# A change to a kernel

A Trainium2 kernel in Tile for eight cores. Each change is traced through the code before it is run; then its result is given, and at the end why.

## The inputs

From the reference program:

~~~python
kernel_name = 'mk_adaln_ffn_d1_seqx_r2_a36507'
~~~

The reference program's inputs, by name, type and shape, before any split over the cores:

~~~text
x: bfloat16 [4, 1024, 1024]
fside_BxSxS_0: bfloat16 [4, 1024, 1024]
cond_512: bfloat16 [4, 256]
L0_cond_w: bfloat16 [1024]
L0_cond_u: bfloat16 [1024]
L0_ffn_weight: bfloat16 [1024, 1024]
L0_ffn_bias: bfloat16 [1024]
~~~

## The kernel

This version passes the check below.

~~~python
from concourse import mybir, bass
from concourse.libnrt import PhysicalAddress, logical_to_physical_core_id, get_dma_mask_from_physical
from concourse.masks import make_identity
AF = mybir.ActivationFunctionType
OP = mybir.AluOpType
AX = mybir.AxisListType
ET = mybir.EngineType
BF = mybir.dt.bfloat16
F32 = mybir.dt.float32
CORES = ("core_a", "core_b", "hbm")
NB = 4
ORDER = """
Ta0 c1 va0 Tb0 kca0 kcb0 cw cpe c2 eka0 cs ce vb0 ekva0 T1 cu
c3 wred sl0 id0a0 wsg ekb0 c4 wd euk0 id0b0 sd0a0 wpe1 ekvb0 id10 wcp1 wpe0
sd0b0 v1 in00 eukvo0 wcp0 sd10 c5 kc1 in10 xb10 wbc T2 sn00 ek1 cde0 eukve0
ekm1 cdo0 euk1 v2 id01 sn10 lne0 ekv1 X0 lno0 X1 kc2 id11 rqe0 cne0 ek2
sd01 eukvo1 cno0 sd11 rqo0 in01 eukve1 in11 nme0 tabS nmo0 xb12 cde1 a2a0 sig0 cdo1
sn01 X2 xb01 sig1 id02 sn11 X3 sl2 xb02 g00 id12 g10 sig2 xb00 f0a0 sd02
f0b0 sig3 ekv2 f1a0 o00 tabE f1b0 snd00 lne1 sd12 cne1 rqe1 o10 xb11 lno1 in02
snd10 in12 nme1 euk2 cno1 eukve2 T3 sn02 rqo1 cde2 nmo1 v3 a2a1 sn12 lne2 cdo2
rqe2 eukvo2 kc3 lno2 cne2 g01 rqo2 cno2 nme2 ek3 nmo2 f0a1 g11 a2a2 id03 sl3
f0b1 ekv3 f1a1 sd03 euk3 o01 id13 in03 snd01 f1b1 sd13 eukve3 in13 o11 cde3 g02
sn03 cdo3 g12 lne3 lno3 f0a2 sn13 snd11 rqo3 f0b2 rqe3 eukvo3 cne3 o02 cno3 nme3
snd02 f1a2 nmo3 a2a3 f1b2 xb03 o12 g03 g13 snd12 f0a3 xb13 f0b3 o03 f1a3 snd03
f1b3 o13 snd13
""".split()
GATE = 'VGGV'
WCOPY = 'S'
EKV_POOL = '123'
EUK = 'dass'
C4 = 'G'
WRED = 'S'
WSG = 'V'
E30 = 10686474581524.463
def input_shard_spec():
    return {
        "x": (None, CORES, None),
        "fside_BxSxS_0": (None, None, CORES),
        "L0_cond_w": (CORES,),
        "L0_cond_u": (CORES,),
        "L0_ffn_weight": (CORES, None),
    }
def kernel(tc, ins, outs):
    nc = tc.nc
    V, S, G, T, SP = nc.vector, nc.scalar, nc.gpsimd, nc.tensor, nc.sync
    x, kv, cond = ins["x"], ins["fside_BxSxS_0"], ins["cond_512"]
    w, u = ins["L0_cond_w"], ins["L0_cond_u"]
    wt, bias = ins["L0_ffn_weight"], ins["L0_ffn_bias"]
    out = outs[0]
    groups = [list(range(8))]
    with (
        tc.sbuf_pool(name="const", bufs=1) as cp,
        tc.sbuf_pool(name="work", bufs=2) as wp,
        tc.psum_pool(name="ptr", bufs=2) as ptr,
        tc.psum_pool(name="pu", bufs=2) as pu,
        tc.psum_pool(name="pf", bufs=2) as pf,
        tc.psum_pool(name="po", bufs=2) as po,
    ):
        wall = cp.tile([128, 8, 1024], BF, name="wall")
        arecv = [cp.tile([128, 8, 128], BF, name=f"arecv{b}") for b in range(NB)]
        orecv = [cp.tile([128, 7, 1024], BF, name=f"orecv{b}") for b in range(NB)]
        kload0 = [cp.tile([128, 4, 128], BF, name=f"kload0{h}") for h in range(2)]
        kload = [None] + [cp.tile([128, 8, 128], BF, name=f"kload{b}") for b in range(1, NB)]
        xrow = [cp.tile([128, 1024], BF, name=f"xrow{b}") for b in range(NB)]
        wsb = cp.tile([128, 1024], BF, name="wsb")
        condr = cp.tile([NB, 256], BF, name="condr")
        wu = cp.tile([128, 2], BF, name="wu")
        biasb = cp.tile([128, 1024], BF, name="biasb")
        def load_k0(h):
            SP.dma_start(out=kload0[h][:], in_=kv[0, h * 512 : (h + 1) * 512].rearrange("(p j) c -> p j c", j=4))
        def load_k(b):
            SP.dma_start(out=kload[b][:], in_=kv[b].rearrange("(p j) c -> p j c", j=8))
        with tc.manual_schedule(engines={ET.SP}):
            load_k0(0)
            SP.dma_start(out=condr[:], in_=cond[:, :])
            load_k0(1)
            SP.dma_start(out=wu[:, 0:1], in_=w[:].rearrange("(c o) -> c o", o=1))
            SP.dma_start(out=wu[:, 1:2], in_=u[:].rearrange("(c o) -> c o", o=1))
            load_k(1)
            SP.dma_start(out=wsb[:], in_=wt[:, :])
            for b in range(NB):
                SP.dma_start(out=xrow[b][:], in_=x[b])
            SP.dma_start(out=biasb[:], in_=bias[:].rearrange("(o f) -> o f", o=1).broadcast_to([128, 1024]))
            load_k(2)
            load_k(3)
        pid = SP.partition_id()
        ident = cp.tile([128, 128], BF, name="ident")
        make_identity(nc, ident[:])
        def small(name, n=NB, p=128):
            return cp.tile([p, n], F32, name=name)
        ones, sums, sdiag = small("ones", 128, NB), small("sums", 1, NB), small("sdiag", NB, NB)
        tf, dec, dec2, fac, lnfac, cap = (small(n) for n in ("tf", "dec", "dec2", "fac", "lnfac", "cap"))
        slackb, uf, eu, kcap, e1, tiny, thirty, lnhalf, asum, al2 = (
            small(n, 1) for n in ("slackb", "uf", "eu", "kcap", "e1", "tiny", "thirty", "lnhalf", "asum", "al2")
        )
        diag = cp.tile([128, NB, 128], BF, name="diag")
        sgn = cp.tile([128, 1024], BF, name="sgn")
        wdiag = cp.tile([128, 128], BF, name="wdiag")
        wmine = cp.tile([128, 1024], BF, name="wmine")
        sig = [cp.tile([128, 8, 128], BF, name=f"sig{b}") for b in range(NB)]
        dummy = cp.tile([128, 512], BF, name="dummy")
        xb = [cp.tile([128, 1024], F32, name=f"xb{b}") for b in range(NB)]
        st = [dict() for _ in range(NB)]
        g = {}
        ops = {}
        with (
            tc.collective(
                replica_groups=groups,
                shared_outs=[wall[:]] + [t[:] for t in arecv] + [t[:] for t in orecv],
                sems=1 + 3 * NB,
            ) as cc,
            tc.manual_schedule(engines={ET.Activation, ET.PE, ET.DVE, ET.Pool, ET.SP}),
        ):
            sw, sa, so = cc.sems[0], cc.sems[1 : 1 + NB], cc.sems[1 + NB :]
            def warm(n):
                ps = po.tile([128, 512], F32, name="pout")
                for _ in range(n):
                    T.matmul(ps[:], dummy[:, 0:128], dummy[:], start=True, stop=True)
            def c1():
                V.tensor_reduce(sums[:], condr[:], AX.X, OP.add)
                V.tensor_scalar(sdiag[:], ident[0:NB, 0:NB], sums[:, 0:1], None, OP.mult)
            def cpe():
                g["pc"] = pu.tile([128, NB], F32, name="pc", tag="u")
                T.matmul(g["pc"][:], ones[:], sdiag[:], start=True, stop=True)
            def cw():
                S.activation(e1[:], wu[:, 0:1], AF.Exp)
                S.activation(e1[:], e1[:], AF.Exp, scale=-1.0, bias=lnhalf[:, 0:1])
            def c2():
                V.tensor_scalar(tf[:], g["pc"][:], -1.0, 80.0, OP.mult, OP.min)
            def ce():
                S.activation(tf[:], tf[:], AF.Exp)
            def c3():
                V.tensor_scalar(tf[:], tf[:], 1.0, None, OP.add)
                V.reciprocal(tf[:], tf[:])
                V.tensor_scalar(dec[:], tf[:], 1.0, e1[:, 0:1], OP.add, OP.mult)
                V.tensor_scalar(diag[:, 0, :], ident[:], dec[:, 0:1], None, OP.mult)
                V.tensor_tensor(dec2[:], dec[:], dec[:], OP.mult)
            def cs():
                V.tensor_copy(uf[:], wu[:, 1:2])
                V.tensor_scalar(slackb[:], uf[:], -1.0, 30.0, OP.mult, OP.add)
                V.tensor_scalar(kcap[:], slackb[:], 30.0, 88.0, OP.max, OP.min)
            def cu():
                S.activation(eu[:], uf[:], AF.Exp)
            def c4():
                eng = G if C4 == "G" else V
                eng.tensor_scalar(fac[:], tf[:], 0.2, 0.8, OP.mult, OP.add)
                eng.tensor_scalar(cap[:], fac[:], 1e8, None, OP.mult)
                for b in range(1, NB):
                    eng.tensor_scalar(diag[:, b, :], ident[:], dec[:, b : b + 1], None, OP.mult)
            def c5():
                S.activation(lnfac[:], fac[:], AF.Ln)
            def wred():
                if WRED == "S":
                    S.activation(wmine[:], wsb[:], AF.Abs, accum_out=asum[:, 0:1])
                else:
                    V.tensor_reduce(asum[:], wsb[:], AX.X, OP.add, apply_absolute_value=True)
            def wsg():
                (G if WSG == "G" else V).tensor_scalar(sgn[:], wsb[:], 0.0, 0.5, OP.is_ge, OP.subtract)
            def wd():
                V.tensor_scalar(al2[:], asum[:], 2.0 / 1024.0, None, OP.mult)
                V.tensor_scalar(wdiag[:], ident[:], al2[:, 0:1], None, OP.mult)
            def wpe(h):
                g[h] = po.tile([128, 512], F32, name="pout")
                for i in range(4):
                    cb = h * 4 + i
                    T.matmul(g[h][:, i * 128 : (i + 1) * 128], sgn[:, cb * 128 : (cb + 1) * 128], wdiag[:], start=True, stop=True)
            def wcp(h):
                cols = slice(h * 512, (h + 1) * 512)
                if WCOPY == "S":
                    S.activation(wmine[:, cols], g[h][:], AF.Copy)
                else:
                    V.tensor_copy(wmine[:, cols], g[h][:])
            def wbc():
                inc = cc.remote_dma_broadcast_einops(wall[:], wmine[:], remote_sem=sw, repeat="R p f -> S p R f")
                cc.wait_inc(sw, inc, acquire=[wall[:]])
            def sig_t(b):
                pt = ptr.tile([128, 8, 128], BF, name="pt")
                for j in range(8):
                    T.transpose(pt[:, j, :], xrow[b][:, j * 128 : (j + 1) * 128], ident[:])
                st[b]["sigt"] = pt
            def sigmoid(b):
                S.activation(sig[b][:], st[b]["sigt"][:], AF.Sigmoid)
            def tiles0():
                st[0]["pt"] = ptr.tile([128, 2, 2, 2, 128], BF, name="pt")
                for n, bufs in (("v", 3), ("kc", 2), ("E", 2), ("ekv", 2)):
                    st[0][n] = wp.tile([128, 2, 512], BF, name=n, bufs=bufs)
                st[0]["ek"] = st[0]["E"]
            def half(n, h, split=False):
                t = st[0][n][:, :, 256 * h : 256 * h + 256]
                return t.rearrange("c e (p j) -> c e j p", j=2) if split else t
            def t0(h):
                if h == 0:
                    tiles0()
                for j in range(4):
                    T.transpose(st[0]["pt"][:, h, j % 2, j // 2, :], kload0[h][:, j, :], ident[:])
            def kc0(h):
                V.tensor_scalar(half("kc", h, True), st[0]["pt"][:, h], 30.0, None, OP.min)
            def v0(h):
                S.activation(half("v", h, True), st[0]["pt"][:, h], AF.Copy)
            def ek0(h):
                S.activation(half("ek", h), half("kc", h), AF.Exp)
            def ekv0(h):
                V.tensor_tensor(half("ekv", h), half("ek", h), half("v", h), OP.mult)
            def id00(h):
                ek = st[0]["ek"]
                if h == 0:
                    st[0]["ud0"] = pu.tile([128, 512], F32, name="up", tag="u")
                up = st[0]["ud0"]
                T.matmul(up[:, 256 * h : 256 * h + 256], ident[:], ek[:, 0, 256 * h : 256 * h + 256], start=True, stop=False)
                lo = 1 if h == 0 else 256
                T.matmul(up[:, lo : 256 * h + 256], diag[:, 0, :], ek[:, 1, lo - 1 : 256 * h + 255], start=False, stop=True)
            def sd00(h):
                a2 = dec2[:, 0:1].broadcast_to([128, 256])
                if h == 0:
                    st[0]["rd0"] = wp.tile([128, 512], BF, name="rd0")
                res = st[0]["rd0"]
                cols = slice(256 * h, 256 * h + 256)
                V.tensor_tensor_scan(
                    res[:, cols], a2, st[0]["ud0"][:, cols], 0.0 if h == 0 else res[:, 255:256], OP.mult, OP.add
                )
            def front_t(b):
                pt = ptr.tile([128, 2, 4, 128], BF, name="pt")
                for j in range(8):
                    T.transpose(pt[:, j % 2, j // 2, :], kload[b][:, j, :], ident[:])
                st[b]["pt"] = pt
            def front_v(b):
                v = wp.tile([128, 2, 512], BF, name="v", bufs=3)
                S.activation(v[:].rearrange("c e (p j) -> c e j p", j=4), st[b]["pt"][:], AF.Copy)
                st[b]["v"] = v
            def front_kc(b):
                st[b]["kc"] = wp.tile([128, 2, 512], BF, name="kc")
                V.tensor_scalar(st[b]["kc"][:], st[b]["v"][:], kcap[:, 0:1] if EUK[b] == "a" else 30.0, None, OP.min)
            def front_ek(b):
                st[b]["ek"] = st[b]["E"] = wp.tile([128, 2, 512], BF, name="E")
                S.activation(st[b]["ek"][:], st[b]["kc"][:], AF.Exp)
            def front_ekm(b):
                st[b]["ek"] = wp.tile([128, 2, 512], BF, name="ekm")
                V.tensor_scalar(st[b]["ek"][:], st[b]["E"][:], E30, None, OP.min)
            def front_ekv(b):
                st[b]["ekv"] = wp.tile([128, 2, 512], BF, name="ekv")
                eng = G if str(b) in EKV_POOL else V
                eng.tensor_tensor(st[b]["ekv"][:], st[b]["ek"][:], st[b]["v"][:], OP.mult)
            def front_sl(b):
                st[b]["sl"] = wp.tile([128, 2, 512], F32, name="slack")
                if EUK[b] == "d":
                    V.tensor_scalar(st[b]["sl"][:], st[b]["v"][:], uf[:, 0:1], 30.0, OP.add, OP.min)
                else:
                    S.activation(st[b]["sl"][:], st[b]["v"][:], AF.Relu, scale=-1.0, bias=slackb[:, 0:1])
            def front_euk(b):
                st[b]["euk"] = wp.tile([128, 2, 512], BF, name="euk")
                if EUK[b] == "a":
                    V.tensor_scalar(st[b]["euk"][:], st[b]["E"][:], eu[:, 0:1], E30, OP.mult, OP.min)
                elif EUK[b] == "d":
                    S.activation(st[b]["euk"][:], st[b]["sl"][:], AF.Exp)
                else:
                    S.activation(st[b]["euk"][:], st[b]["sl"][:], AF.Exp, scale=-1.0, bias=thirty[:, 0:1])
            def front_eukv(b, e):
                if "eukv" not in st[b]:
                    st[b]["eukv"] = wp.tile([128, 2, 512], BF, name="eukv")
                G.tensor_tensor(st[b]["eukv"][:, e, :], st[b]["euk"][:, e, :], st[b]["v"][:, e, :], OP.mult)
            SRC = {"d": "ek", "n": "ekv"}
            def inject(b, nm, back):
                d, src = diag[:, b, :], st[b][SRC[nm]]
                up = pu.tile([128, 512], F32, name="up", tag="u")
                if not back:
                    T.matmul(up[:], ident[:], src[:, 0, :], start=True, stop=False)
                    T.matmul(up[:, 1:512], d, src[:, 1, 0:511], start=False, stop=True)
                else:
                    T.matmul(up[:], ident[:], src[:, 1, :], start=True, stop=False)
                    T.matmul(up[:, 0:511], d, src[:, 0, 1:512], start=False, stop=True)
                st[b][f"u{nm}{back}"] = up
            def scan(b, nm, back):
                a2 = dec2[:, b : b + 1].broadcast_to([128, 512])
                up = st[b][f"u{nm}{back}"]
                res = wp.tile([128, 512], BF, name=f"r{nm}{back}")
                if not back:
                    V.tensor_tensor_scan(res[:], a2, up[:], 0.0, OP.mult, OP.add)
                else:
                    V.tensor_tensor_scan(res[:, ::-1], a2, up[:, ::-1], 0.0, OP.mult, OP.add)
                st[b][f"r{nm}{back}"] = res
            def combine(b, nm, e):
                d, ctr = diag[:, b, :], st[b]["euk" if nm == "d" else "eukv"]
                fe, bo = st[b][f"r{nm}0"], st[b][f"r{nm}1"]
                ps = pf.tile([128, 512], F32, name="ps", tag="f")
                T.matmul(ps[:], ident[:], ctr[:, e, :], start=True, stop=False)
                T.matmul(ps[:], d if e else ident[:], fe[:], start=False, stop=False)
                T.matmul(ps[:], ident[:] if e else d, bo[:], start=False, stop=True)
                st[b][f"c{nm}{e}"] = ps
            def ln(b, e):
                st[b][f"ln{e}"] = wp.tile([128, 512], F32, name=f"ln{e}")
                S.activation(st[b][f"ln{e}"][:], st[b][f"cd{e}"][:], AF.Ln, bias=tiny[:, 0:1])
            def rq(b, e):
                st[b][f"rq{e}"] = wp.tile([128, 512], BF, name=f"rq{e}")
                S.activation(st[b][f"rq{e}"][:], st[b][f"ln{e}"][:], AF.Exp, scale=-1.0, bias=lnfac[:, b : b + 1])
            def num(b, e):
                if "at" not in st[b]:
                    st[b]["at"] = wp.tile([128, 8, 128], BF, name="at")
                atv = st[b]["at"][:].rearrange("c s q -> c (s q)").rearrange("c (m e) -> c e m", e=2)
                V.scalar_tensor_tensor(atv[:, e, :], st[b][f"rq{e}"][:], cap[:, b : b + 1], st[b][f"cn{e}"][:], OP.min, OP.mult)
            def a2a(b):
                inc = cc.remote_dma_broadcast_einops(arecv[b][:], st[b]["at"][:], remote_sem=sa[b], rearrange="R p S q -> S p R q")
                cc.wait_inc(sa[b], inc, acquire=[arecv[b][:]])
            def xbias(b, h):
                cols = slice(h * 512, (h + 1) * 512)
                G.tensor_tensor(xb[b][:, cols], xrow[b][:, cols], biasb[:, cols], OP.add)
            def gate(b, h):
                if "am" not in st[b]:
                    st[b]["am"] = wp.tile([128, 8, 128], BF, name="am")
                blk = slice(4 * h, 4 * h + 4)
                eng = V if GATE[b] == "V" else G
                eng.tensor_tensor(st[b]["am"][:, blk, :], arecv[b][:, blk, :], sig[b][:, blk, :], OP.mult)
            def ffn(b, h, part):
                if part == 0:
                    st[b][f"po{h}"] = po.tile([128, 512], F32, name="pout")
                for r in range(4 * part, 4 * part + 4):
                    T.matmul(
                        st[b][f"po{h}"][:],
                        st[b]["am"][:, r, :],
                        wall[:, 4 * h : 4 * h + 4, r * 128 : (r + 1) * 128],
                        start=r == 0,
                        stop=r == 7,
                    )
            def ffn_out(b, h):
                if "ob" not in st[b]:
                    st[b]["ob"] = wp.tile([128, 1024], BF, name="ob")
                cols = slice(h * 512, (h + 1) * 512)
                V.tensor_tensor(st[b]["ob"][:, cols], st[b][f"po{h}"][:], xb[b][:, cols], OP.add)
            def send(b, h):
                sem, cols, ob = so[2 * b + h], slice(h * 512, (h + 1) * 512), st[b]["ob"]
                for arm in tc.SwitchCoreId([ET.Pool], n=128):
                    rank = arm.logical % 8
                    base = arm.logical - rank
                    node = arm.node_id_4
                    if rank == 0:
                        n = 0
                        for k in range(1, 8):
                            src = logical_to_physical_core_id(base + k, node)
                            n += bin(get_dma_mask_from_physical(src, arm.pa.phys)).count("1")
                        cc.wait_entry_barrier(synchronizes=[])
                        cc.wait_inc(sem, n, acquire=[orecv[b][:, :, cols]])
                    else:
                        dst = PhysicalAddress.from_phys(logical_to_physical_core_id(base, node), node_id=node)
                        cc.remote_dma(
                            orecv[b][:, rank - 1, cols],
                            ob[:, cols],
                            remote_sem=sem,
                            pid=dst.pnc,
                            routing_id=dst.rid,
                            dma_engine_mask=get_dma_mask_from_physical(arm.pa.phys, dst.phys),
                        )
                ov = out[b].rearrange("(r q) o -> q r o", q=128)
                with tc.If(pid == 0):
                    SP.dma_start(out=ov[:, 0, cols], in_=ob[:, cols])
                    SP.dma_start(out=ov[:, 1:8, cols], in_=orecv[b][:, :, cols])
            for f in (c1, cpe, cw, c2, ce, c3, cs, cu, c4, c5, wred, wsg, wd, wbc):
                ops[f.__name__] = f
            ops["tabS"] = lambda: S.preload_act_table_set("sigmoid_and_others")
            ops["tabE"] = lambda: S.preload_act_table_set("natural_log_exp_and_others")
            def add(name, f, *args):
                ops[name] = lambda: f(*args)
            for h in range(2):
                add(f"wpe{h}", wpe, h)
                add(f"wcp{h}", wcp, h)
                for nm, f in (("T", t0), ("kc", kc0), ("v", v0), ("ek", ek0), ("ekv", ekv0), ("id0", id00), ("sd0", sd00)):
                    add(f"{nm}{'ab'[h]}0", f, h)
            for b in range(NB):
                for nm, f in (
                    ("T", front_t), ("v", front_v), ("kc", front_kc), ("ek", front_ek), ("ekv", front_ekv),
                    ("ekm", front_ekm), ("sl", front_sl), ("euk", front_euk), ("X", sig_t), ("sig", sigmoid), ("a2a", a2a),
                ):
                    add(f"{nm}{b}", f, b)
                for h in range(2):
                    e = "eo"[h]
                    for nm in "dn":
                        add(f"i{nm}{h}{b}", inject, b, nm, h)
                        add(f"s{nm}{h}{b}", scan, b, nm, h)
                        add(f"c{nm}{e}{b}", combine, b, nm, h)
                    for nm, f in (("eukv", front_eukv), ("ln", ln), ("rq", rq), ("nm", num)):
                        add(f"{nm}{e}{b}", f, b, h)
                    for nm, f in (("g", gate), ("xb", xbias), ("o", ffn_out), ("snd", send)):
                        add(f"{nm}{h}{b}", f, b, h)
                    add(f"f{h}a{b}", ffn, b, h, 0)
                    add(f"f{h}b{b}", ffn, b, h, 1)
            S.preload_act_table_set("natural_log_exp_and_others")
            V.memset(dummy[:], 0.0)
            V.memset(lnhalf[:], -0.6931471805599453)
            V.memset(tiny[:], 1e-19)
            V.memset(thirty[:], 30.0)
            V.memset(ones[:], 1.0)
            warm(7)
            for name in ORDER:
                ops[name]()
~~~

## The check

Each version is built for the chip and then run in the instruction-level simulator with its race detector on. The run must end, and the outputs must be finite and agree with the reference within bounds. A version can fail by a data race, a semaphore race, a deadlock, NaN or inf, wrong values, a read of memory that it has not written, or a refusal by the build. The simulator fills memory that was never written with NaN and refuses most reads of bytes that still belong to an earlier tile. Tile gives a tile its slot at its first write; tiles of one tag take their slots in the order in which the code first writes them, while other ready work may be reordered; a deadlock over slots is found when the kernel is built. The race detector takes semaphore waits and drains, with what follows from them, as order. Queue order serves between TensorE's matmuls and transposes, except in the row-tile case below; on another engine it does not order a compute instruction's write after an earlier compute instruction's read, whatever the distance. It also counts as data races, when nothing orders them, two engines on one PSUM bank and 32-partition quadrant, reads included; two matmuls from different row tiles of one tiling mode into one bank and quadrant; and two Pool instructions in which different Q7 cores both read or both write the same 16 partitions, the cores being counted from each operand's start partition. A wait on an engine's compute instruction covers its earlier compute instructions. Most reads of SBUF or PSUM bytes last written under another tensor's name are refused, padding included.

## Change 1, to the kernel above

~~~diff
--- before.py
+++ after.py
@@ -10,24 +10,25 @@
 CORES = ("core_a", "core_b", "hbm")
 NB = 4
 ORDER = """
-Ta0 c1 va0 Tb0 kca0 kcb0 cw cpe c2 eka0 cs ce vb0 ekva0 T1 cu
-c3 wred sl0 id0a0 wsg ekb0 c4 wd euk0 id0b0 sd0a0 wpe1 ekvb0 id10 wcp1 wpe0
-sd0b0 v1 in00 eukvo0 wcp0 sd10 c5 kc1 in10 xb10 wbc T2 sn00 ek1 cde0 eukve0
-ekm1 cdo0 euk1 v2 id01 sn10 lne0 ekv1 X0 lno0 X1 kc2 id11 rqe0 cne0 ek2
-sd01 eukvo1 cno0 sd11 rqo0 in01 eukve1 in11 nme0 tabS nmo0 xb12 cde1 a2a0 sig0 cdo1
-sn01 X2 xb01 sig1 id02 sn11 X3 sl2 xb02 g00 id12 g10 sig2 xb00 f0a0 sd02
-f0b0 sig3 ekv2 f1a0 o00 tabE f1b0 snd00 lne1 sd12 cne1 rqe1 o10 xb11 lno1 in02
-snd10 in12 nme1 euk2 cno1 eukve2 T3 sn02 rqo1 cde2 nmo1 v3 a2a1 sn12 lne2 cdo2
-rqe2 eukvo2 kc3 lno2 cne2 g01 rqo2 cno2 nme2 ek3 nmo2 f0a1 g11 a2a2 id03 sl3
-f0b1 ekv3 f1a1 sd03 euk3 o01 id13 in03 snd01 f1b1 sd13 eukve3 in13 o11 cde3 g02
-sn03 cdo3 g12 lne3 lno3 f0a2 sn13 snd11 rqo3 f0b2 rqe3 eukvo3 cne3 o02 cno3 nme3
-snd02 f1a2 nmo3 a2a3 f1b2 xb03 o12 g03 g13 snd12 f0a3 xb13 f0b3 o03 f1a3 snd03
-f1b3 o13 snd13
+Ta0 c1 cpe kca0 cw cs Tb0 c2 eka0 ce va0 kcb0 vb0 c3 ekb0 T1
+wsg id0a0 v1 sl0 id0b0 sd0a0 wred kc1 X0 ekva0 c4 euk0 id10 ekvb0 wd X1
+wpe0 sd0b0 c5 ek1 in00 wpe1 cu sd10 c7 xb02 ekm1 c6 wcp1 cde0 sn00 wcp0
+eukve0 wbc in10 lne0 sn10 cdo0 rqe0 eukvo0 id01 lno0 euk1 id11 ekv1 rqo0 sd01 cne0
+tabS cno0 sd11 xb10 in01 sig0 nmo0 in11 X2 xb00 nme0 sig1 a2a0 X3 sig2 sn01
+xb01 T2 sig3 g10 eukvo1 g00 cde1 v2 cdo1 kc2 xb13 f0a0 tabE sn11 eukve1 aek2
+f0b0 xb11 ek2 f1a0 o00 id02 lne1 snd00 sd02 f1b0 lno1 rqe1 o10 cne1 ekv2 rqo1
+nme1 cno1 nmo1 sl2 T3 snd10 a2a1 id12 euk2 in02 eukve2 in12 sd12 v3 kc3 cde2
+aek3 g01 cdo2 sn02 ek3 g11 f0a1 sn12 id03 lne2 id13 eukvo2 f0b1 lno2 rqe2 cne2
+sd03 ekv3 rqo2 o01 cno2 nme2 sl3 snd01 f1a1 nmo2 f1b1 a2a2 euk3 sd13 in03 eukve3
+o11 in13 snd11 cde3 sn03 cdo3 lne3 g02 sn13 lno3 g12 f0a2 rqo3 rqe3 cne3 eukvo3
+nme3 f0b2 xb12 cno3 o02 snd02 nmo3 f1a2 a2a3 f1b2 xb03 o12 g03 snd12 g13 f0a3
+f0b3 o0x3 o0y3 f1a3 snd0x3 snd0y3 f1b3 o1x3 o1y3 snd1x3 snd1y3
 """.split()
 GATE = 'VGGV'
 WCOPY = 'S'
 EKV_POOL = '123'
 EUK = 'dass'
+INJ_DVE = '23'
 C4 = 'G'
 WRED = 'S'
 WSG = 'V'
@@ -58,7 +59,12 @@
     ):
         wall = cp.tile([128, 8, 1024], BF, name="wall")
         arecv = [cp.tile([128, 8, 128], BF, name=f"arecv{b}") for b in range(NB)]
-        orecv = [cp.tile([128, 7, 1024], BF, name=f"orecv{b}") for b in range(NB)]
+        pieces = [
+            [(i * n, n) for i in range(1024 // n)] for n in (512, 512, 512, 256)
+        ]
+        orecv = [
+            [cp.tile([128, 7, n], BF, name=f"orecv{b}_{lo}") for lo, n in pieces[b]] for b in range(NB)
+        ]
         kload0 = [cp.tile([128, 4, 128], BF, name=f"kload0{h}") for h in range(2)]
         kload = [None] + [cp.tile([128, 8, 128], BF, name=f"kload{b}") for b in range(1, NB)]
         xrow = [cp.tile([128, 1024], BF, name=f"xrow{b}") for b in range(NB)]
@@ -89,25 +95,30 @@
         def small(name, n=NB, p=128):
             return cp.tile([p, n], F32, name=name)
         ones, sums, sdiag = small("ones", 128, NB), small("sums", 1, NB), small("sdiag", NB, NB)
-        tf, dec, dec2, fac, lnfac, cap = (small(n) for n in ("tf", "dec", "dec2", "fac", "lnfac", "cap"))
-        slackb, uf, eu, kcap, e1, tiny, thirty, lnhalf, asum, al2 = (
-            small(n, 1) for n in ("slackb", "uf", "eu", "kcap", "e1", "tiny", "thirty", "lnhalf", "asum", "al2")
+        tf, dec, dec2, fac, lnfac, cap, lnf, lna = (small(n) for n in ("tf", "dec", "dec2", "fac", "lnfac", "cap", "lnf", "lna"))
+        half1, slackb, uf, eu, kcap, ew, e1, tiny, thirty, lnhalf, asum, al2 = (
+            small(n, 1) for n in ("half1", "slackb", "uf", "eu", "kcap", "ew", "e1", "tiny", "thirty", "lnhalf", "asum", "al2")
         )
-        diag = cp.tile([128, NB, 128], BF, name="diag")
+        diag = [cp.tile([128, 128], BF, name=f"diag{b}") for b in range(NB)]
         sgn = cp.tile([128, 1024], BF, name="sgn")
         wdiag = cp.tile([128, 128], BF, name="wdiag")
         wmine = cp.tile([128, 1024], BF, name="wmine")
         sig = [cp.tile([128, 8, 128], BF, name=f"sig{b}") for b in range(NB)]
         dummy = cp.tile([128, 512], BF, name="dummy")
-        xb = [cp.tile([128, 1024], F32, name=f"xb{b}") for b in range(NB)]
+        xb = [[cp.tile([128, 512], F32, name=f"xb{b}{h}") for h in range(2)] for b in range(NB)]
+        aek = {}
+        for b in map(int, INJ_DVE):
+            aek[b] = [cp.tile([128, 513], BF, name=f"aek{b}{e}") for e in range(2)]
+            G.memset(aek[b][0][:, 512:513], 0.0)
+            G.memset(aek[b][1][:, 0:1], 0.0)
         st = [dict() for _ in range(NB)]
         g = {}
         ops = {}
         with (
             tc.collective(
                 replica_groups=groups,
-                shared_outs=[wall[:]] + [t[:] for t in arecv] + [t[:] for t in orecv],
-                sems=1 + 3 * NB,
+                shared_outs=[wall[:]] + [t[:] for t in arecv] + [t[:] for ts in orecv for t in ts],
+                sems=1 + NB + sum(len(p) for p in pieces),
             ) as cc,
             tc.manual_schedule(engines={ET.Activation, ET.PE, ET.DVE, ET.Pool, ET.SP}),
         ):
@@ -123,8 +134,8 @@
                 g["pc"] = pu.tile([128, NB], F32, name="pc", tag="u")
                 T.matmul(g["pc"][:], ones[:], sdiag[:], start=True, stop=True)
             def cw():
-                S.activation(e1[:], wu[:, 0:1], AF.Exp)
-                S.activation(e1[:], e1[:], AF.Exp, scale=-1.0, bias=lnhalf[:, 0:1])
+                S.activation(ew[:], wu[:, 0:1], AF.Exp)
+                S.activation(e1[:], ew[:], AF.Exp, scale=-1.0, bias=lnhalf[:, 0:1])
             def c2():
                 V.tensor_scalar(tf[:], g["pc"][:], -1.0, 80.0, OP.mult, OP.min)
             def ce():
@@ -133,7 +144,7 @@
                 V.tensor_scalar(tf[:], tf[:], 1.0, None, OP.add)
                 V.reciprocal(tf[:], tf[:])
                 V.tensor_scalar(dec[:], tf[:], 1.0, e1[:, 0:1], OP.add, OP.mult)
-                V.tensor_scalar(diag[:, 0, :], ident[:], dec[:, 0:1], None, OP.mult)
+                V.tensor_scalar(diag[0][:], ident[:], dec[:, 0:1], None, OP.mult)
                 V.tensor_tensor(dec2[:], dec[:], dec[:], OP.mult)
             def cs():
                 V.tensor_copy(uf[:], wu[:, 1:2])
@@ -146,7 +157,11 @@
                 eng.tensor_scalar(fac[:], tf[:], 0.2, 0.8, OP.mult, OP.add)
                 eng.tensor_scalar(cap[:], fac[:], 1e8, None, OP.mult)
                 for b in range(1, NB):
-                    eng.tensor_scalar(diag[:, b, :], ident[:], dec[:, b : b + 1], None, OP.mult)
+                    eng.tensor_scalar(diag[b][:], ident[:], dec[:, b : b + 1], None, OP.mult)
+            def c7():
+                S.activation(lnf[:], tf[:], AF.Ln, scale=0.5, bias=half1[:, 0:1])
+            def c6():
+                V.tensor_scalar(lna[:], lnf[:], ew[:, 0:1], None, OP.subtract)
             def c5():
                 S.activation(lnfac[:], fac[:], AF.Ln)
             def wred():
@@ -180,35 +195,35 @@
                 st[b]["sigt"] = pt
             def sigmoid(b):
                 S.activation(sig[b][:], st[b]["sigt"][:], AF.Sigmoid)
-            def tiles0():
-                st[0]["pt"] = ptr.tile([128, 2, 2, 2, 128], BF, name="pt")
-                for n, bufs in (("v", 3), ("kc", 2), ("E", 2), ("ekv", 2)):
-                    st[0][n] = wp.tile([128, 2, 512], BF, name=n, bufs=bufs)
-                st[0]["ek"] = st[0]["E"]
-            def half(n, h, split=False):
-                t = st[0][n][:, :, 256 * h : 256 * h + 256]
-                return t.rearrange("c e (p j) -> c e j p", j=2) if split else t
+            def interleave(t):
+                return t.rearrange("c e (p j) -> c e j p", j=2)
             def t0(h):
+                pt = st[0][f"pt{h}"] = ptr.tile([128, 2, 2, 128], BF, name="pt")
+                for j in range(4):
+                    T.transpose(pt[:, j % 2, j // 2, :], kload0[h][:, j, :], ident[:])
+            def kc0(h):
+                kc = st[0][f"kc{h}"] = cp.tile([128, 2, 256], BF, name=f"kc0{h}")
+                V.tensor_scalar(interleave(kc[:]), st[0][f"pt{h}"][:], 30.0, None, OP.min)
+            def v0(h):
                 if h == 0:
-                    tiles0()
-                for j in range(4):
-                    T.transpose(st[0]["pt"][:, h, j % 2, j // 2, :], kload0[h][:, j, :], ident[:])
-            def kc0(h):
-                V.tensor_scalar(half("kc", h, True), st[0]["pt"][:, h], 30.0, None, OP.min)
-            def v0(h):
-                S.activation(half("v", h, True), st[0]["pt"][:, h], AF.Copy)
+                    st[0]["v"] = wp.tile([128, 2, 512], BF, name="v", bufs=3)
+                S.activation(interleave(st[0]["v"][:, :, 256 * h : 256 * h + 256]), st[0][f"pt{h}"][:], AF.Copy)
             def ek0(h):
-                S.activation(half("ek", h), half("kc", h), AF.Exp)
+                ek = st[0][f"ek{h}"] = cp.tile([128, 2, 256], BF, name=f"ek0{h}")
+                S.activation(ek[:], st[0][f"kc{h}"][:], AF.Exp)
             def ekv0(h):
-                V.tensor_tensor(half("ekv", h), half("ek", h), half("v", h), OP.mult)
+                if h == 0:
+                    st[0]["ekv"] = wp.tile([128, 2, 512], BF, name="ekv")
+                cols = slice(256 * h, 256 * h + 256)
+                V.tensor_tensor(st[0]["ekv"][:, :, cols], st[0][f"ek{h}"][:], st[0]["v"][:, :, cols], OP.mult)
             def id00(h):
-                ek = st[0]["ek"]
-                if h == 0:
-                    st[0]["ud0"] = pu.tile([128, 512], F32, name="up", tag="u")
-                up = st[0]["ud0"]
-                T.matmul(up[:, 256 * h : 256 * h + 256], ident[:], ek[:, 0, 256 * h : 256 * h + 256], start=True, stop=False)
-                lo = 1 if h == 0 else 256
-                T.matmul(up[:, lo : 256 * h + 256], diag[:, 0, :], ek[:, 1, lo - 1 : 256 * h + 255], start=False, stop=True)
+                ea, eb = st[0]["ek0"], st[0].get("ek1")
+                up = st[0][f"ud0{h}"] = pu.tile([128, 512], F32, name="up", tag="u")
+                cur = ea if h == 0 else eb
+                T.matmul(up[:, 0:256], ident[:], cur[:, 0, :], start=True, stop=False)
+                if h == 1:
+                    T.matmul(up[:, 0:1], diag[0][:], ea[:, 1, 255:256], start=False, stop=False)
+                T.matmul(up[:, 1:256], diag[0][:], cur[:, 1, 0:255], start=False, stop=True)
             def sd00(h):
                 a2 = dec2[:, 0:1].broadcast_to([128, 256])
                 if h == 0:
@@ -216,8 +231,15 @@
                 res = st[0]["rd0"]
                 cols = slice(256 * h, 256 * h + 256)
                 V.tensor_tensor_scan(
-                    res[:, cols], a2, st[0]["ud0"][:, cols], 0.0 if h == 0 else res[:, 255:256], OP.mult, OP.add
+                    res[:, cols], a2, st[0][f"ud0{h}"][:, 0:256], 0.0 if h == 0 else res[:, 255:256], OP.mult, OP.add
                 )
+            def id10():
+                ea, eb = st[0]["ek0"], st[0]["ek1"]
+                up = st[0]["ud1"] = pu.tile([128, 512], F32, name="up", tag="u")
+                T.matmul(up[:, 0:256], ident[:], ea[:, 1, :], start=True, stop=False)
+                T.matmul(up[:, 256:512], ident[:], eb[:, 1, :], start=True, stop=False)
+                T.matmul(up[:, 0:255], diag[0][:], ea[:, 0, 1:256], start=False, stop=False)
+                T.matmul(up[:, 255:511], diag[0][:], eb[:, 0, :], start=False, stop=True)
             def front_t(b):
                 pt = ptr.tile([128, 2, 4, 128], BF, name="pt")
                 for j in range(8):
@@ -236,6 +258,9 @@
             def front_ekm(b):
                 st[b]["ek"] = wp.tile([128, 2, 512], BF, name="ekm")
                 V.tensor_scalar(st[b]["ek"][:], st[b]["E"][:], E30, None, OP.min)
+            def front_aek(b):
+                S.activation(aek[b][0][:, 0:512], st[b]["kc"][:, 0, :], AF.Exp, bias=lna[:, b : b + 1])
+                S.activation(aek[b][1][:, 1:513], st[b]["kc"][:, 1, :], AF.Exp, bias=lna[:, b : b + 1])
             def front_ekv(b):
                 st[b]["ekv"] = wp.tile([128, 2, 512], BF, name="ekv")
                 eng = G if str(b) in EKV_POOL else V
@@ -255,12 +280,20 @@
                 else:
                     S.activation(st[b]["euk"][:], st[b]["sl"][:], AF.Exp, scale=-1.0, bias=thirty[:, 0:1])
             def front_eukv(b, e):
-                if "eukv" not in st[b]:
-                    st[b]["eukv"] = wp.tile([128, 2, 512], BF, name="eukv")
-                G.tensor_tensor(st[b]["eukv"][:, e, :], st[b]["euk"][:, e, :], st[b]["v"][:, e, :], OP.mult)
+                st[b][f"eukv{e}"] = wp.tile([128, 512], BF, name=f"eukv{e}")
+                G.tensor_tensor(st[b][f"eukv{e}"][:], st[b]["euk"][:, e, :], st[b]["v"][:, e, :], OP.mult)
             SRC = {"d": "ek", "n": "ekv"}
             def inject(b, nm, back):
-                d, src = diag[:, b, :], st[b][SRC[nm]]
+                if b == 0 and nm == "d":
+                    return id10()
+                d, src = diag[b][:], st[b][SRC[nm]]
+                if nm == "d" and b in aek:
+                    up = st[b][f"u{nm}{back}"] = wp.tile([128, 512], BF, name=f"ub{back}")
+                    if back:
+                        V.tensor_tensor(up[:], src[:, 1, :], aek[b][0][:, 1:513], OP.add)
+                    else:
+                        V.tensor_tensor(up[:], src[:, 0, :], aek[b][1][:, 0:512], OP.add)
+                    return
                 up = pu.tile([128, 512], F32, name="up", tag="u")
                 if not back:
                     T.matmul(up[:], ident[:], src[:, 0, :], start=True, stop=False)
@@ -279,10 +312,11 @@
                     V.tensor_tensor_scan(res[:, ::-1], a2, up[:, ::-1], 0.0, OP.mult, OP.add)
                 st[b][f"r{nm}{back}"] = res
             def combine(b, nm, e):
-                d, ctr = diag[:, b, :], st[b]["euk" if nm == "d" else "eukv"]
+                d = diag[b][:]
+                ctr = st[b]["euk"][:, e, :] if nm == "d" else st[b][f"eukv{e}"][:]
                 fe, bo = st[b][f"r{nm}0"], st[b][f"r{nm}1"]
                 ps = pf.tile([128, 512], F32, name="ps", tag="f")
-                T.matmul(ps[:], ident[:], ctr[:, e, :], start=True, stop=False)
+                T.matmul(ps[:], ident[:], ctr, start=True, stop=False)
                 T.matmul(ps[:], d if e else ident[:], fe[:], start=False, stop=False)
                 T.matmul(ps[:], ident[:] if e else d, bo[:], start=False, stop=True)
                 st[b][f"c{nm}{e}"] = ps
@@ -302,57 +336,57 @@
                 cc.wait_inc(sa[b], inc, acquire=[arecv[b][:]])
             def xbias(b, h):
                 cols = slice(h * 512, (h + 1) * 512)
-                G.tensor_tensor(xb[b][:, cols], xrow[b][:, cols], biasb[:, cols], OP.add)
+                G.tensor_tensor(xb[b][h][:], xrow[b][:, cols], biasb[:, cols], OP.add)
             def gate(b, h):
-                if "am" not in st[b]:
-                    st[b]["am"] = wp.tile([128, 8, 128], BF, name="am")
+                st[b][f"am{h}"] = wp.tile([128, 4, 128], BF, name=f"am{h}")
                 blk = slice(4 * h, 4 * h + 4)
                 eng = V if GATE[b] == "V" else G
-                eng.tensor_tensor(st[b]["am"][:, blk, :], arecv[b][:, blk, :], sig[b][:, blk, :], OP.mult)
+                eng.tensor_tensor(st[b][f"am{h}"][:], arecv[b][:, blk, :], sig[b][:, blk, :], OP.mult)
             def ffn(b, h, part):
                 if part == 0:
                     st[b][f"po{h}"] = po.tile([128, 512], F32, name="pout")
                 for r in range(4 * part, 4 * part + 4):
                     T.matmul(
                         st[b][f"po{h}"][:],
-                        st[b]["am"][:, r, :],
+                        st[b][f"am{part}"][:, r % 4, :],
                         wall[:, 4 * h : 4 * h + 4, r * 128 : (r + 1) * 128],
                         start=r == 0,
                         stop=r == 7,
                     )
-            def ffn_out(b, h):
-                if "ob" not in st[b]:
-                    st[b]["ob"] = wp.tile([128, 1024], BF, name="ob")
-                cols = slice(h * 512, (h + 1) * 512)
-                V.tensor_tensor(st[b]["ob"][:, cols], st[b][f"po{h}"][:], xb[b][:, cols], OP.add)
-            def send(b, h):
-                sem, cols, ob = so[2 * b + h], slice(h * 512, (h + 1) * 512), st[b]["ob"]
+            def ffn_out(b, i):
+                lo, n = pieces[b][i]
+                h, c = lo // 512, lo % 512
+                ob = st[b][f"ob{i}"] = wp.tile([128, n], BF, name=f"ob{i}_{n}")
+                V.tensor_tensor(ob[:], st[b][f"po{h}"][:, c : c + n], xb[b][h][:, c : c + n], OP.add)
+            def send(b, i):
+                lo, n = pieces[b][i]
+                sem, ob, dst_t = so[sum(len(p) for p in pieces[:b]) + i], st[b][f"ob{i}"], orecv[b][i]
                 for arm in tc.SwitchCoreId([ET.Pool], n=128):
                     rank = arm.logical % 8
                     base = arm.logical - rank
                     node = arm.node_id_4
                     if rank == 0:
-                        n = 0
+                        inc = 0
                         for k in range(1, 8):
                             src = logical_to_physical_core_id(base + k, node)
-                            n += bin(get_dma_mask_from_physical(src, arm.pa.phys)).count("1")
+                            inc += bin(get_dma_mask_from_physical(src, arm.pa.phys)).count("1")
                         cc.wait_entry_barrier(synchronizes=[])
-                        cc.wait_inc(sem, n, acquire=[orecv[b][:, :, cols]])
+                        cc.wait_inc(sem, inc, acquire=[dst_t[:]])
                     else:
                         dst = PhysicalAddress.from_phys(logical_to_physical_core_id(base, node), node_id=node)
                         cc.remote_dma(
-                            orecv[b][:, rank - 1, cols],
-                            ob[:, cols],
+                            dst_t[:, rank - 1, :],
+                            ob[:],
                             remote_sem=sem,
                             pid=dst.pnc,
                             routing_id=dst.rid,
                             dma_engine_mask=get_dma_mask_from_physical(arm.pa.phys, dst.phys),
                         )
-                ov = out[b].rearrange("(r q) o -> q r o", q=128)
+                ov = out[b].rearrange("(r q) o -> q r o", q=128)[:, :, lo : lo + n]
                 with tc.If(pid == 0):
-                    SP.dma_start(out=ov[:, 0, cols], in_=ob[:, cols])
-                    SP.dma_start(out=ov[:, 1:8, cols], in_=orecv[b][:, :, cols])
-            for f in (c1, cpe, cw, c2, ce, c3, cs, cu, c4, c5, wred, wsg, wd, wbc):
+                    SP.dma_start(out=ov[:, 0, :], in_=ob[:])
+                    SP.dma_start(out=ov[:, 1:8, :], in_=dst_t[:])
+            for f in (c1, cpe, cw, c2, ce, c3, cs, cu, c4, c5, c6, c7, wred, wsg, wd, wbc):
                 ops[f.__name__] = f
             ops["tabS"] = lambda: S.preload_act_table_set("sigmoid_and_others")
             ops["tabE"] = lambda: S.preload_act_table_set("natural_log_exp_and_others")
@@ -366,7 +400,7 @@
             for b in range(NB):
                 for nm, f in (
                     ("T", front_t), ("v", front_v), ("kc", front_kc), ("ek", front_ek), ("ekv", front_ekv),
-                    ("ekm", front_ekm), ("sl", front_sl), ("euk", front_euk), ("X", sig_t), ("sig", sigmoid), ("a2a", a2a),
+                    ("ekm", front_ekm), ("aek", front_aek), ("sl", front_sl), ("euk", front_euk), ("X", sig_t), ("sig", sigmoid), ("a2a", a2a),
                 ):
                     add(f"{nm}{b}", f, b)
                 for h in range(2):
@@ -377,14 +411,19 @@
                         add(f"c{nm}{e}{b}", combine, b, nm, h)
                     for nm, f in (("eukv", front_eukv), ("ln", ln), ("rq", rq), ("nm", num)):
                         add(f"{nm}{e}{b}", f, b, h)
-                    for nm, f in (("g", gate), ("xb", xbias), ("o", ffn_out), ("snd", send)):
+                    for nm, f in (("g", gate), ("xb", xbias)):
                         add(f"{nm}{h}{b}", f, b, h)
+                    names = (f"{h}",) if b < 3 else (f"{h}x", f"{h}y")
+                    for q, nm in enumerate(names):
+                        add(f"o{nm}{b}", ffn_out, b, len(names) * h + q)
+                        add(f"snd{nm}{b}", send, b, len(names) * h + q)
                     add(f"f{h}a{b}", ffn, b, h, 0)
                     add(f"f{h}b{b}", ffn, b, h, 1)
             S.preload_act_table_set("natural_log_exp_and_others")
             V.memset(dummy[:], 0.0)
             V.memset(lnhalf[:], -0.6931471805599453)
             V.memset(tiny[:], 1e-19)
+            V.memset(half1[:], 0.5)
             V.memset(thirty[:], 30.0)
             V.memset(ones[:], 1.0)
             warm(7)
~~~

### Trace

1. The diff, hunk by hunk.
- `ORDER` is rewritten, with new names `c6`, `c7`, `aek2`, `aek3` and `o0x3`..`snd1y3`. `INJ_DVE = '23'` is new.
- `orecv` becomes pieces of 512 columns (256 for batch 3), with a semaphore count to match.
- New small tiles are `lnf`, `lna`, `half1` and `ew`. `diag`, `xb`, `am`, `eukv` and `ob` are split, and `aek` tiles of 513 columns are added.
- `cw`, `c3` and `c4` follow the new tiles; `c6` and `c7` compute `lna`.
- Batch 0's front uses tiles per half. `id00` takes one PSUM tile per half, and a new `id10` takes one bank (tag `u`).
- `front_aek` is added, and a DVE form of `inject` writes `ub0`/`ub1`.
- `combine`, `xbias`, `gate`, `ffn`, `ffn_out`, `send` and the registrations follow the splits.

2. Does every op in `ORDER` find its inputs traced? `c7` precedes `c6`, and `c6` precedes `aek2`. `cw` writes `ew` before `c6` reads it. `half1` has its memset before the loop. `cs` precedes `sl0` and `kc1`, `cu` precedes `euk1`, and `c4` precedes `c5`. `kc2` precedes `aek2`, and `ek2` precedes `id02`. `wcp1` and `wcp0` precede `wbc`. All inputs are there.

3. Is the `aek` arithmetic right? `dec` is `(tf+1)*e1` with e1 = 0.5·exp(−ew). `lnf` is ln(0.5·tf+0.5) and `lna` subtracts `ew`, so exp(kc+lna) = dec·exp(kc). The forward sum reads `aek[b][1][:, 0:512]`: column 0 is the memset zero and column m is odd element m−1. The backward sum reads `aek[b][0][:, 1:513]`, whose last column is the memset zero. Both match the matmul form, and every byte is written. The scan then takes `up` as bf16 in SBUF at partition 0, the start quadrant of `dec2`. This closes.

4. Are the slots of tag `u` freed in time? The first-write order is pc, id0a0, id0b0, id10, in00, in10, id01, id11, in01, in11, in02, in12, in03, in13, over two slots. id0b0 needs `c2`, id10 needs `sd0a0`, in00 needs `sd0b0`, in10 needs `sd10`, id01 needs `sn00`, and id11 needs `sn10`. Each stands earlier in `ORDER`. Later, in02 needs `sn01`, in12 needs `sn11`, in03 needs `sn02` and in13 needs `sn12`; all stand earlier. No cycle is found.

5. Tag `pt` runs Ta0, Tb0, T1, X0, X1, X2, X3, T2, T3. X2 follows `sig0`, X3 follows `sig1`, T2 follows `sig2` and T3 follows `sig3`. Tag `f`: `cne0` follows `lne0`, `cno0` follows `lno0`, and `cde1` follows `nme0`; batches 2 and 3 have the same shape. Tag `pout`: `f0a1` follows `o00`. These close.

6. Do activation tables fit? From `tabS` to `tabE` the Scalar queue has `sig0`..`sig3` and `v2` (Copy). `c7`'s Ln precedes `tabS`, and `aek2`'s Exp follows `tabE`. This closes.

7. Sends: the pieces are 2+2+2+4 = 10, so there are 1+4+10 = 15 semaphores and `so` has ten entries. For batch 3 the base is 6 and i runs 0..3, giving 6..9. `o1y3` is index 2·1+1 = 3, columns 768..1023, h=1, c=256. The inner counter is renamed `inc`, so `n` keeps the width. Each semaphore has one wait for all seven senders. This closes.

8. `ffn` part 0 reads `am0[:, r % 4]` for r 0..3 and part 1 reads `am1` for r 4..7. `gate` h=0 and h=1 write exactly those blocks, and `g10 g00` both precede `f0a0` and `f0b0`. This closes.

9. Space. The old total is about 132 KiB of `const` plus 70 KiB of `work`, or 202 KiB. The new tiles add 4 KiB for kc0/ek0, 4.1 KiB for `aek`, 4 KiB for `ub` and 4 KiB for the 256-wide `ob`, giving about 218 KiB if both slots of each tag are reserved. The Trainium skill's SBUF page gives 224 KiB active and about 208 KiB after the descriptor scratch. The sum lies between the two. The printed lines do not show how the pools reserve single-use tags or how much scratch this build takes, so a refusal stays possible and is not shown.

10. `id00`, h=0: `up[:, 0:256]` with `start=True`, then `up[:, 1:256]` accumulates. For h=1, in its own bank, column 0 accumulates `ea[:, 1, 255:256]` and columns 1..255 accumulate `cur`. There is one start per bank, and `sd00` reads columns 0..255 only. This is right.

11. `id10` has two starts in one bank. Does the first group survive the second?
`T.matmul(up[:, 0:256], ident[:], ea[:, 1, :], start=True, stop=False)`
`T.matmul(up[:, 256:512], ident[:], eb[:, 1, :], start=True, stop=False)`
The tile is 512 fp32, one 2 KiB bank. The Trainium skill's PSUM page says that a first matmul clears the written bits, not the data, over the whole bank on the quadrants it writes, whichever columns it covers. After the second line, columns 256..511 have their bits set and columns 0..255 hold data with clear bits.

12. The third matmul, `up[:, 0:255], diag[0][:], ea[:, 0, 1:256], start=False`, meets clear bits and overwrites. The odd term `ea[:, 1, m]` is lost for m = 0..254. The fourth writes 255..510: column 255 has a clear bit, so it overwrites and loses `ea[:, 1, 255]`; columns 256..510 add correctly; column 511 keeps its single term. So 256 of 512 columns lack their identity term. TensorE completes matmuls in program order, so no schedule changes this.

13. Does the loss reach the output? `sd10` scans `st[0]["ud1"]` backwards into `rd1`, and `cde0` and `cdo0` add `rd1` into batch 0's denominators. `lne0`, `rqe0` and their odd twins invert those, `nme0`/`nmo0` multiply the numerator, and the result passes through `a2a0`, `gate` and `ffn` to `out[0]`. The numerator's `in10` still has one start and is complete. The denominators are therefore too small in the first half of the sequence, by a share of the order of the backward sum. All terms are positive and finite, so nothing becomes NaN. The bound and weight scale are not printed, but an error this systematic should exceed a usual bound.

14. Ranking. The certain fault is the second `start=True` in `id10`, which drops half of a backward injection in batch 0. The space total would come first if the build reserves all that step 9 counted, but that is not established. The forecast is a run that ends with finite, wrong values in batch 0.

Verdict before the run: it gives wrong values (chance of passing: 7 in 100).

### Result

The version was refused by the build.

~~~text
ValueError: Not enough space for pool "work" with 78 kb per partition, max_allocated=0 in MemoryType.SB. There was 67.5 kb per partition left
Pool allocated at kernel.py:60
~~~

## Trying a fix

Step 9's sum is the refusal: `work` asks 78 kb, its 70 plus `ub` and the 256-wide `ob`; 67.5 are left beside `const`. Single slots for `slack`, `ln`, `ekm`, `ub` and the 256-wide `ob` save 14. The `id10` fault of steps 11 and 12 is mended too.

~~~diff
--- before.py
+++ after.py
@@ -238,7 +238,8 @@
                 up = st[0]["ud1"] = pu.tile([128, 512], F32, name="up", tag="u")
                 T.matmul(up[:, 0:256], ident[:], ea[:, 1, :], start=True, stop=False)
+                T.matmul(up[:, 0:255], diag[0][:], ea[:, 0, 1:256], start=False, stop=False)
+                T.matmul(up[:, 255:256], diag[0][:], eb[:, 0, 0:1], start=False, stop=True)
                 T.matmul(up[:, 256:512], ident[:], eb[:, 1, :], start=True, stop=False)
-                T.matmul(up[:, 0:255], diag[0][:], ea[:, 0, 1:256], start=False, stop=False)
-                T.matmul(up[:, 255:511], diag[0][:], eb[:, 0, :], start=False, stop=True)
+                T.matmul(up[:, 256:511], diag[0][:], eb[:, 0, 1:256], start=False, stop=True)
             def front_t(b):
                 pt = ptr.tile([128, 2, 4, 128], BF, name="pt")
@@ -257,5 +258,5 @@
                 S.activation(st[b]["ek"][:], st[b]["kc"][:], AF.Exp)
             def front_ekm(b):
-                st[b]["ek"] = wp.tile([128, 2, 512], BF, name="ekm")
+                st[b]["ek"] = wp.tile([128, 2, 512], BF, name="ekm", bufs=1)
                 V.tensor_scalar(st[b]["ek"][:], st[b]["E"][:], E30, None, OP.min)
             def front_aek(b):
@@ -267,5 +268,5 @@
                 eng.tensor_tensor(st[b]["ekv"][:], st[b]["ek"][:], st[b]["v"][:], OP.mult)
             def front_sl(b):
-                st[b]["sl"] = wp.tile([128, 2, 512], F32, name="slack")
+                st[b]["sl"] = wp.tile([128, 2, 512], F32, name="slack", bufs=1)
                 if EUK[b] == "d":
                     V.tensor_scalar(st[b]["sl"][:], st[b]["v"][:], uf[:, 0:1], 30.0, OP.add, OP.min)
@@ -289,5 +290,5 @@
                 d, src = diag[b][:], st[b][SRC[nm]]
                 if nm == "d" and b in aek:
-                    up = st[b][f"u{nm}{back}"] = wp.tile([128, 512], BF, name=f"ub{back}")
+                    up = st[b][f"u{nm}{back}"] = wp.tile([128, 512], BF, name=f"ub{back}", bufs=1)
                     if back:
                         V.tensor_tensor(up[:], src[:, 1, :], aek[b][0][:, 1:513], OP.add)
@@ -322,5 +323,5 @@
                 st[b][f"c{nm}{e}"] = ps
             def ln(b, e):
-                st[b][f"ln{e}"] = wp.tile([128, 512], F32, name=f"ln{e}")
+                st[b][f"ln{e}"] = wp.tile([128, 512], F32, name=f"ln{e}", bufs=1)
                 S.activation(st[b][f"ln{e}"][:], st[b][f"cd{e}"][:], AF.Ln, bias=tiny[:, 0:1])
             def rq(b, e):
@@ -357,5 +358,5 @@
                 lo, n = pieces[b][i]
                 h, c = lo // 512, lo % 512
-                ob = st[b][f"ob{i}"] = wp.tile([128, n], BF, name=f"ob{i}_{n}")
+                ob = st[b][f"ob{i}"] = wp.tile([128, n], BF, name=f"ob{i}_{n}", bufs=2 if n == 512 else 1)
                 V.tensor_tensor(ob[:], st[b][f"po{h}"][:, c : c + n], xb[b][h][:, c : c + n], OP.add)
             def send(b, i):
~~~

`work` falls to 64 kb, 3.5 under what was left. `ekm` and each 256-wide `ob` are written for one batch only; in `ORDER` each `slack`, `ln` and `ub` is read before its tag's next first write, so no slot cycle follows. `id10` now finishes columns 0 to 255 before the second start clears the bank's bits. Another fault hidden behind the refusal remains the main risk. Chance of passing: 85 in 100.

The patched version passed the check.

The pass confirms that 64 kb fits and that the slot reuse builds without deadlock. The version was not run on a chip. The patch cures the space fault. `ub` could have kept two slots, since 66 fits. The four `kc0`/`ek0` half tiles were another place to save. No run tested the `id10` hunk alone, so its need rests on the reading in steps 11 and 12.

## Why change 1 failed

The rule that decides the case is the language's: tiles of one tag share `bufs` slots of the largest size. `work` has `bufs=2`, so a tag written once still reserves two slots unless its call says otherwise.

Before the change these lines were protected by a smaller total. `work` had no `ub` pair and one `ob` tag for all batches, and `const` lacked the `aek` tiles and the four half tiles, about 8 KiB together.

On a chip. The build refuses this version, so no program exists and nothing reaches a chip.

The trace in hindsight. Step 9 went wrong. Its sum, "about 218 KiB", was sound. It then left the case open because the total lay between 224 and 208, and claimed that the printed lines "do not show how the pools reserve single-use tags". The Trainium skill's SBUF page gives about 208 KiB usable on trn2 after the descriptor scratch, and `wp.tile([128, n], BF, name=f"ob{i}_{n}")` takes two slots though each 256-wide tag is written once. Nor did that question decide the case: with one slot each for `ekm` and the four 256-wide `ob` tags, the tags written for one batch only, `work` would still need 74 kb against 67.5. A total about 10 KiB over should have been the verdict.

Step 14 ranked a run-time fault above a build refusal, which comes first, so its forecast of a run that ends with wrong values was false.

Steps 11 and 12 hold by the PSUM page, but no run showed the wrong values that they predict.

To carry over. When a change adds tiles or splits them into new tag names, add the largest tile of every tag times its `bufs`, single-use tags included, to the constants, and hold the total against the roughly 208 KiB usable per partition on trn2. Settle that before ranking any run-time fault.
